# A change to a kernel

A Trainium2 kernel in Tile for eight cores. Each change is traced through the code before it is run; then its result is given, and at the end why.

## The inputs

From the reference program:

~~~python
kernel_name = 'mk_sandwich_d2_jaxref_r4_734202'
~~~

The reference program's inputs, by name, type and shape, before any split over the cores:

~~~text
L0_attn_x: bfloat16 [4, 1024, 256]
L0_attn_Wq: bfloat16 [256, 256]
L0_attn_Wk: bfloat16 [256, 256]
L0_attn_Wv: bfloat16 [256, 256]
L0_ffn_theta: bfloat16 [256, 256]
L0_ffn_phi: bfloat16 [256, 256]
L0_ffn_theta_noise: bfloat16 [256, 256]
L0_ffn_phi_noise: bfloat16 [256, 256]
L1_attn_w_qkv: bfloat16 [3, 16, 16, 256]
L1_attn_w_o: bfloat16 [256, 256]
L1_ffn_w1_w: bfloat16 [1024, 256]
L1_ffn_w1_s: bfloat16 [1024]
L1_ffn_w2_w: bfloat16 [1024, 256]
L1_ffn_w2_s: bfloat16 [1024]
L1_ffn_h1_w: bfloat16 [1024, 1024]
L1_ffn_h1_s: bfloat16 [1024]
L1_ffn_h2_w: bfloat16 [1024, 1024]
L1_ffn_h2_s: bfloat16 [1024]
L1_ffn_w3_w: bfloat16 [256, 1024]
L1_ffn_w3_s: bfloat16 [256]
~~~

## The kernel

This version passes the check below.

~~~python
import math
import ml_dtypes
import numpy as np
import concourse.bass as bass
import concourse.tile as tile
from concourse import mybir
BF = mybir.dt.bfloat16
F32 = mybir.dt.float32
ACT = mybir.ActivationFunctionType
ALU = mybir.AluOpType
AX = mybir.AxisListType
GROUPS = [list(range(8))]
SAFE = 0.92
LAG = 3
EPS = 1e-5
ALL8 = ("core_a", "core_b", "hbm")
def input_shard_spec():
    return {
        "L0_attn_x": (("core_a", "core_b"), None, None),
        "L1_ffn_w1_w": (ALL8, None),
        "L1_ffn_w2_w": (ALL8, None),
        "L1_ffn_h1_w": (ALL8, None),
        "L1_ffn_h2_w": (ALL8, None),
        "L1_ffn_w3_w": (None, ALL8),
        "L1_ffn_w1_s": (ALL8,),
        "L1_ffn_w2_s": (ALL8,),
        "L1_ffn_h1_s": (ALL8,),
        "L1_ffn_h2_s": (ALL8,),
    }
def const_table():
    t = np.zeros((2, 128, 192), np.float32)
    i = np.arange(128)
    q = np.arange(64)
    for j in range(2):
        ok = (i[None, :] <= i[:, None]) if j == 1 else (i[None, :] < i[:, None])
        t[j, :, 0:128] = np.where(ok, 0.0, -1e30)
        t[j, 0:64, 128:192] = q[:, None] <= q[None, :]
        t[j, 64:128, 128:192] = (q[:, None] <= q[None, :]) if j == 1 else (q[:, None] < q[None, :])
    return t.astype(ml_dtypes.bfloat16)
def diag_table():
    t = np.zeros((2, 128, 2, 2, 64), np.float32)
    q = np.arange(128)[:, None]
    for j in range(2):
        for b in range(2):
            k = 64 * b + np.arange(64)[None, :]
            t[j, :, b, 0] = np.where(k <= q, 0.0, -1e30)
            t[j, :, b, 1] = np.where((k <= q) if j == 1 else (k < q), 0.0, -1e30)
    return t.reshape(2, 128, 2, 128).astype(ml_dtypes.bfloat16)
def static_table():
    t = np.zeros((128, 264), np.float32)
    i = np.arange(128)
    t[:, 0:128] = np.eye(128)
    t[:, 128:256] = np.where(i[None, :] <= i[:, None], 0.0, -1e30)
    t[:, 256:264] = i[:, None] // 16 == np.arange(8)[None, :]
    return t.astype(ml_dtypes.bfloat16)
def kernel(tc, ins, outs):
    nc = tc.nc
    out = outs[0]
    V, S, P, G, D = nc.vector, nc.scalar, nc.tensor, nc.gpsimd, nc.sync
    with (
        tc.sbuf_pool(name="cst", bufs=1) as cst,
        tc.sbuf_pool(name="wk", bufs=2) as wk,
        tc.psum_pool(name="ps", bufs=1) as ps,
    ):
        def psA(shape, dt=F32, name="pa"):
            return ps.tile(shape, dt, name=name, tag="pa", bufs=3)
        def psS(shape, dt=F32, name="pS"):
            return ps.tile(shape, dt, name=name, tag="pS", bufs=2)
        def copy(eng, out, in_):
            (eng.copy if eng is S else eng.tensor_copy)(out=out, in_=in_)
        jd = D.partition_id() % 2
        jp = P.partition_id() % 2
        pid_g = G.partition_id()
        jg = pid_g % 2
        ctab = nc.inline_tensor(const_table(), name="ctab")
        stab = nc.inline_tensor(static_table(), name="stab")
        xb = cst.tile([128, 4, 2, 256], BF, name="xb")
        x_src = ins["L0_attn_x"][0].rearrange("(w p two) d -> p w two d", p=128, two=2)
        CS = cst.tile([128, 264], BF, name="CS")
        for w in range(2):
            D.dma_start(out=xb[:, 2 * w:2 * w + 2], in_=x_src[:, 2 * w:2 * w + 2])
            if w == 0:
                D.dma_start(out=CS[:], in_=stab[:])
        ang = [cst.tile([128, 2, 512], BF, name=f"ang{n}") for n in range(2)]
        D.dma_start(out=ang[1][:, 0], in_=ins["L0_ffn_phi"].rearrange("(b p) d -> p b d", p=128))
        D.dma_start(out=ang[1][:, 1], in_=ins["L0_ffn_phi_noise"].rearrange("(b p) d -> p b d", p=128))
        e0 = cst.tile([128, 4096], BF, name="e0")
        e1 = cst.tile([128, 4096], BF, name="e1")
        wqkv_n = e1[:, 2048:3584].rearrange("p (b m) -> p b m", b=6)
        D.dma_start(out=wqkv_n, in_=ins["L1_attn_w_qkv"].rearrange("q h k m -> (q h k) m").rearrange("(b p) m -> p b m", p=128))
        C = cst.tile([128, 192], BF, name="C")
        D.dma_start(out=C[:], in_=ctab[bass.ds(jd, 1)].rearrange("o p c -> (o p) c"))
        ident = CS[:, 0:128]
        mbias = [CS[:, 128:256], C[:, 0:128]]
        hmask = CS[:, 256:264]
        mask01 = C[:, 128:192]
        def load(nm, src, shape, eng, dt=BF):
            t = cst.tile(shape, dt, name=nm)
            eng.dma_start(out=t[:], in_=src)
            return t
        wqk_n = e1[:, 0:1024].rearrange("p (n b d) -> p n b d", n=2, b=2)
        S.dma_start(out=wqk_n[:, 0], in_=ins["L0_attn_Wq"].rearrange("(b p) d -> p b d", p=128))
        S.dma_start(out=wqk_n[:, 1], in_=ins["L0_attn_Wk"].rearrange("(b p) d -> p b d", p=128))
        S.dma_start(out=ang[0][:, 0], in_=ins["L0_ffn_theta"].rearrange("(b p) d -> p b d", p=128))
        S.dma_start(out=ang[0][:, 1], in_=ins["L0_ffn_theta_noise"].rearrange("(b p) d -> p b d", p=128))
        wv_n = load("wv_n", ins["L0_attn_Wv"].rearrange("(b p) d -> p b d", p=128), [128, 2, 256], S)
        wo_n = load("wo_n", ins["L1_attn_w_o"].rearrange("(b p) d -> p b d", p=128), [128, 2, 256], D)
        w12_n = cst.tile([128, 2, 256], BF, name="w12_n")
        D.dma_start(out=w12_n[:, 0], in_=ins["L1_ffn_w1_w"][:])
        D.dma_start(out=w12_n[:, 1], in_=ins["L1_ffn_w2_w"][:])
        h_n = cst.tile([128, 2, 1024], BF, name="h_n")
        D.dma_start(out=h_n[:, 0], in_=ins["L1_ffn_h1_w"][:])
        D.dma_start(out=h_n[:, 1], in_=ins["L1_ffn_h2_w"][:])
        sc_b = cst.tile([128, 6], BF, name="sc_b")
        D.dma_start(out=sc_b[:, 4:6], in_=ins["L1_ffn_w3_s"].rearrange("(b p) -> p b", p=128))
        w3_n = load("w3_n", ins["L1_ffn_w3_w"].rearrange("(b p) i -> p b i", p=128), [128, 2, 128], D)
        for n, k in enumerate(["w1_s", "w2_s", "h1_s", "h2_s"]):
            D.dma_start(out=sc_b[:, n:n + 1], in_=ins["L1_ffn_" + k].rearrange("(p b) -> p b", b=1))
        epsb = cst.tile([128, 1], F32, name="epsb")
        V.memset(epsb[:], EPS)
        floor = cst.tile([128, 1], F32, name="floor")
        V.memset(floor[:], 2.0 ** -60)
        csT = cst.tile([128, 2, 512], BF, name="csT")
        MAGIC = 12582912.0
        bia = cst.tile([128, 2], F32, name="bia")
        G.memset(bia[:, 0:1], 0.25)
        G.memset(bia[:, 1:2], MAGIC)
        S.preload_act_table_set("silu_and_others")
        lane = ["e"]
        def small(n, name):
            return wk.tile([128, n], F32, name=name, tag=f"{name}{lane[0]}", bufs=8 if lane[0] == "e" else 4)
        def mean_var(src, mv):
            st = small(6, "st")
            V.bn_stats(out=st[:], in_=src)
            V.bn_aggr(out=mv, in_=st[:])
        def rstd_of(var, n, eps=True):
            r = small(n, "rstd")
            S.activation(out=r[:], in_=var, func=ACT.Ln, bias=epsb[:] if eps else 0.0)
            S.activation(out=r[:], in_=r[:], func=ACT.Exp, scale=-0.5)
            return r
        def rstd_newton(var, n, eps=True, between=lambda n: None):
            v, y, t = (wk.tile([128, n], F32, name="nw" + c, tag="nw" + c, bufs=4) for c in "vyt")
            if eps:
                V.tensor_scalar(out=v[:], in0=var, scalar1=EPS, scalar2=None, op0=ALU.add)
                var = v[:]
            between(0)
            V.tensor_scalar(out=t[:].bitcast(mybir.dt.int32), in0=var.bitcast(mybir.dt.int32), scalar1=1, scalar2=None, op0=ALU.arith_shift_right)
            between(1)
            V.tensor_scalar(out=y[:].bitcast(mybir.dt.int32), in0=t[:].bitcast(mybir.dt.int32), scalar1=-1, scalar2=0x5F3759DF, op0=ALU.mult, op1=ALU.add)
            for i in range(2):
                between(2 + 3 * i)
                V.scalar_tensor_tensor(out=t[:], in0=y[:], scalar=-0.5, in1=y[:], op0=ALU.mult, op1=ALU.mult)
                between(3 + 3 * i)
                V.tensor_tensor(out=t[:], in0=t[:], in1=var, op=ALU.mult)
                between(4 + 3 * i)
                V.scalar_tensor_tensor(out=y[:], in0=t[:], scalar=1.5, in1=y[:], op0=ALU.add, op1=ALU.mult)
            return y
        def rstd_row(var, n, eps=True):
            assert n == 1 and eps
            v, y, t = (wk.tile([128, 1], F32, name="nr" + c, tag="nw" + c, bufs=4) for c in "vyt")
            I32 = mybir.dt.int32
            V.tensor_scalar(out=v[:], in0=var, scalar1=EPS, scalar2=256.0, op0=ALU.add, op1=ALU.mult)
            V.tensor_scalar(out=t[:].bitcast(I32), in0=v[:].bitcast(I32), scalar1=1, scalar2=None, op0=ALU.arith_shift_right)
            V.tensor_scalar(out=y[:].bitcast(I32), in0=t[:].bitcast(I32), scalar1=-1, scalar2=0x5F3759DF, op0=ALU.mult, op1=ALU.add)
            for c in (3.0, 12.0):
                V.scalar_tensor_tensor(out=t[:], in0=v[:], scalar=y[:], in1=y[:], op0=ALU.mult, op1=ALU.mult)
                V.tensor_scalar(out=y[:], in0=t[:], scalar1=c, scalar2=y[:], op0=ALU.subtract, op1=ALU.mult)
            return y
        def transpose_group(blocks, dst, eng):
            pt = psA([128, len(blocks), 128], BF, name="wtp")
            for i, b in enumerate(blocks):
                P.transpose(out=pt[:, i], in_=b, identity=ident)
            copy(eng, dst, pt[:])
        wqkT = e1[:, 1024:2048].rearrange("p (n b d) -> p n b d", n=2, b=2)
        A = cst.tile([128, 2, 256], BF, name="A")
        xn = e0[:, 0:2048].rearrange("p (w s d) -> p w s d", s=2, w=4)
        xnT = e0[:, 2048:4096].rearrange("p (k s q) -> p k s q", k=2, s=2)
        GT = cst.tile([128, 2, 512], BF, name="GT")
        xo = cst.tile([128, 4, 256], BF, name="xo")
        mv0 = cst.tile([128, 8, 2], F32, name="mv0")
        ta, tu = ([wk.tile([128, 512], F32, name=f"ang_{c}", tag="f2k", bufs=4) for _ in range(2)] for c in "au")
        def stat(hf, i):
            mean_var(xb[:, 2 * hf + i // 2, i % 2], mv0[:, 4 * hf + i])
        def norm(hf, r0):
            for i in range(4):
                V.tensor_scalar(out=xn[:, 2 * hf + i // 2, i % 2], in0=xb[:, 2 * hf + i // 2, i % 2],
                                scalar1=mv0[:, 4 * hf + i, 0:1], scalar2=r0[:, 4 * hf + i:4 * hf + i + 1], op0=ALU.subtract, op1=ALU.mult)
        def xpose(hf):
            for s in range(2):
                transpose_group([xn[:, 2 * hf + w, s, 128 * k:128 * (k + 1)] for k in range(2) for w in range(2)],
                                xnT[:, :, s, 256 * hf:256 * hf + 256].rearrange("p k (w q) -> p k w q", w=2), S)
        def turns(n, eng):
            if eng is S:
                S.activation(out=ta[n][:], in_=ta[n][:], func=ACT.Identity, scale=1.0 / (2 * math.pi), bias=bia[:, 0:1] if n == 0 else 0.0)
                S.activation(out=tu[n][:], in_=ta[n][:], func=ACT.Identity, bias=bia[:, 1:2])
            else:
                V.tensor_scalar(out=ta[n][:], in0=ta[n][:], scalar1=1.0 / (2 * math.pi), scalar2=0.0 if n else 0.25, op0=ALU.mult, op1=ALU.add)
                V.tensor_scalar(out=tu[n][:], in0=ta[n][:], scalar1=MAGIC, scalar2=None, op0=ALU.add)
        def angle(n):
            V.scalar_tensor_tensor(out=ta[n][:], in0=tu[n][:], scalar=-MAGIC, in1=ta[n][:], op0=ALU.add, op1=ALU.subtract)
        def gram(hf):
            for jb in range(2):
                pG = psA([128, 256], name="pG")
                for ib in range(2):
                    P.matmul(out=pG[:], lhsT=A[:, ib, 128 * jb:128 * (jb + 1)],
                             rhs=xnT[:, ib, bass.ds(jp, 1), 256 * hf:256 * (hf + 1)].rearrange("p o q -> p (o q)"), start=ib == 0, stop=ib == 1)
                copy(S if jb else V, GT[:, jb, 256 * hf:256 * (hf + 1)], pG[:])
        ET = mybir.EngineType
        wqkvT = cst.tile([128, 2, 768], BF, name="wqkvT")
        absG = e1[:, 3584:4096]
        ok8 = cst.tile([8, 2], BF, name="ok8")
        G.memset(ok8[:, 1:2], 1.0)
        safe_i = cst.tile([1, 1], mybir.dt.int32, name="safe_i")
        gmax = cst.tile([8, 1], F32, name="gmax")
        def qkvT():
            for k in range(2):
                transpose_group([wqkv_n[:, b, 128 * k:128 * (k + 1)] for b in range(6)], wqkvT[:, k].rearrange("p (b q) -> p b q", b=6), S)
        def grams():
            pg = psA([128, 4, 128], name="pgram")
            for b in range(4):
                for k in range(2):
                    P.matmul(out=pg[:, b], lhsT=wqkvT[:, k, 128 * b:128 * (b + 1)], rhs=wqkvT[:, k, 128 * b:128 * (b + 1)], start=k == 0, stop=k == 1)
            S.activation(out=absG, in_=pg[:].rearrange("p b q -> p (b q)"), func=ACT.Abs)
        def bound():
            pr = psA([8, 512], name="prow")
            P.matmul(out=pr[:], lhsT=hmask, rhs=absG, start=True, stop=True)
            V.tensor_reduce(out=gmax[:], in_=pr[:], axis=AX.X, op=ALU.max)
            V.tensor_scalar(out=ok8[:, 0:1], in0=gmax[:], scalar1=SAFE, scalar2=None, op0=ALU.is_le)
        def safety():
            pc = psA([1, 1], name="pcnt")
            P.matmul(out=pc[:], lhsT=ok8[:, 0:1], rhs=ok8[:, 1:2], start=True, stop=True)
            V.tensor_copy(out=safe_i[:], in_=pc[:])
        hm = cst.tile([128, 8, 128], BF, name="hm")
        peh = [cst.tile([128, 8, 128], BF, name=f"peh{n}") for n in range(2)]
        kT = [cst.tile([128, 2, 2, 128], BF, name=f"kT{t}") for t in range(4)]
        va = [cst.tile([128, 2, 16, 17], BF, name=f"va{t}") for t in range(4)]
        with tc.manual_schedule(engines={ET.Activation, ET.Pool, ET.DVE, ET.PE}):
            for n in range(2):
                G.memset(peh[n][:], 0.0)
            for t in range(4):
                G.memset(va[t][:], 1.0)
            for n in range(2):
                transpose_group([wqk_n[:, n, ib, 128 * db:128 * (db + 1)] for db in range(2) for ib in range(2)],
                                wqkT[:, n].rearrange("p a (b q) -> p (a b) q", b=2), S)
            for n in range(2):
                G.tensor_tensor(out=ta[n][:], in0=ang[n][:, 0], in1=ang[n][:, 1], op=ALU.add)
            G.tensor_copy(out=hm[:], in_=hmask.unsqueeze(2).to_broadcast([128, 8, 128]))
            G.tensor_copy(out=xo[:], in_=xb[:, :, bass.ds(jg, 1)].rearrange("p w o d -> p w (o d)"))
            for i in range(8):
                stat(i // 4, i % 4)
            r0 = rstd_newton(mv0[:, :, 1], 8)
            for ib in range(2):
                pA = psA([128, 256])
                for db in range(2):
                    P.matmul(out=pA[:], lhsT=wqkT[:, 0, db, 128 * ib:128 * (ib + 1)], rhs=wqkT[:, 1, db], start=db == 0, stop=db == 1)
                S.mul(out=A[:, ib], in_=pA[:], mul=1.0 / 16)
            turns(0, S)
            qkvT()
            norm(0, r0)
            norm(1, r0)
            xpose(0)
            xpose(1)
            grams()
            angle(0)
            turns(1, V)
            angle(1)
            S.activation(out=tu[0][:], in_=ta[0][:], func=ACT.Sin, scale=-6.283185)
            gram(0)
            bound()
            S.activation(out=csT[:, :, 256:512], in_=ta[1][:].rearrange("p (b o) -> p b o", b=2), func=ACT.Sin, scale=-6.283185)
            G.tensor_scalar(out=csT[:, :, 0:256], in0=tu[0][:].rearrange("p (b o) -> p b o", b=2), scalar1=-1.0, scalar2=None, op0=ALU.add)
            S.preload_act_table_set("natural_log_exp_and_others")
            gram(1)
            safety()
        safe = nc.values_load(safe_i[:], min_val=0, max_val=8)
        made = {}
        def once(shape, dt, name):
            if name not in made:
                made[name] = cst.tile(shape, dt, name=name)
            return made[name]
        def body(guard):
            lane[0] = "a"
            def centre(dst, src, eng, nm):
                for b in range(2):
                    mv = once([128, 2], F32, name=f"cm_{nm}{b}")
                    mean_var(src[b], mv[:])
                    eng.tensor_scalar(out=dst[b], in0=src[b], scalar1=mv[:, 0:1], scalar2=None, op0=ALU.subtract)
            def post_ln(src, res, dst, var_extra=None, rstd=rstd_of, evac=False):
                mv = small(2, "mv")
                mean_var(src, mv[:])
                if evac:
                    e = wk.tile([128, 256], F32, name="evac", tag=f"z{lane[0]}", bufs=1)
                    S.copy(out=e[:], in_=src)
                    src = e[:]
                if var_extra is not None:
                    V.tensor_tensor(out=mv[:, 1:2], in0=mv[:, 1:2], in1=var_extra, op=ALU.add)
                r = rstd(mv[:, 1:2], 1, eps=var_extra is None)
                V.scalar_tensor_tensor(out=dst, in0=src, scalar=r[:], in1=res, op0=ALU.mult, op1=ALU.add)
            def pre_norm_T(x, dst, eng, rstd=rstd_of):
                mv = small(2, "mv")
                mean_var(x, mv[:])
                r = rstd(mv[:, 1:2], 1)
                xnb = wk.tile([128, 256], BF, name="xnb", tag=f"xnb{lane[0]}", bufs=2 if lane[0] == "a" else 1)
                V.tensor_scalar(out=xnb[:], in0=x, scalar1=mv[:, 0:1], scalar2=r[:], op0=ALU.subtract, op1=ALU.mult)
                transpose_group([xnb[:, 128 * k:128 * (k + 1)] for k in range(2)], dst, eng)
            x2 = [once([128, 256], F32, name=f"x2_{t}") for t in range(4)]
            x2kv = [once([128, 2, 2, 2, 64], BF, name=f"x2kv{t}") for t in range(4)]
            xs = [once([128, 2, 128], BF, name=f"xs{t}") for t in range(4)]
            xall = [once([128, 8, 256], BF, name=f"xall{t}") for t in range(4)]
            kvc, own = {}, {}
            def layer0(t):
                nk = 128 * (t + 1)
                sp = psS([128, 2, 512])
                for s in range(2):
                    for k in range(2):
                        P.matmul(out=sp[:, s, 0:nk], lhsT=GT[:, k, 128 * t:128 * (t + 1)], rhs=xnT[:, k, s, 0:nk], start=k == 0, stop=k == 1)
                        if k == 0:
                            P.matmul(out=sp[:, s, nk - 128:nk], lhsT=ident, rhs=mbias[s], start=False, stop=False, skip_group_check=True)
                nm = wk.tile([128, 1], F32, name="nm", bufs=4)
                V.tensor_reduce(out=nm[:], in_=sp[:, :, 0:nk], axis=AX.XY, op=ALU.max, negate=True)
                yield
                pr = wk.tile([128, 2, 512], BF, name="pr")
                sm = wk.tile([128, 1], F32, name="sm", bufs=4)
                S.activation(out=pr[:, :, 0:nk], in_=sp[:, :, 0:nk], func=ACT.Exp, bias=nm[:], accum_out=sm[:])
                yield
                prT = wk.tile([128, 2, 4, 128], BF, name="prT")
                pt = psA([128, 2, 4, 128], BF, name="prt")
                for s in range(2):
                    for w in range(t + 1):
                        P.transpose(out=pt[:, s, w], in_=pr[:, s, 128 * w:128 * (w + 1)], identity=ident)
                for s in range(2):
                    copy(V if s else S, prT[:, s, 0:t + 1], pt[:, s, 0:t + 1])
                yield
                U = wk.tile([128, 2, 128], BF, name="U", tag=f"U{t}", bufs=1)
                pu = psA([128, 2, 128], name="pu")
                for db in range(2):
                    for s in range(2):
                        for w in range(t + 1):
                            P.matmul(out=pu[:, db], lhsT=xn[:, w, s, 128 * db:128 * (db + 1)], rhs=prT[:, s, w],
                                     start=(s == 0 and w == 0), stop=(s == 1 and w == t))
                copy(S, U[:], pu[:])
                yield
                py = ps.tile([128, 256], F32, name="py", tag="pa", bufs=3)
                for db in range(2):
                    P.matmul(out=py[:], lhsT=U[:, db], rhs=wv[:, db], start=db == 0, stop=db == 1)
                se = wk.tile([128, 1], F32, name="se", bufs=4)
                V.tensor_scalar(out=se[:], in0=sm[:], scalar1=sm[:], scalar2=EPS, op0=ALU.mult, op1=ALU.mult)
                x1 = wk.tile([128, 256], F32, name="x1", bufs=4)
                post_ln(py[:], xo[:, t], x1[:], var_extra=se[:], evac=True)
                yield
                x1T = wk.tile([128, 2, 128], BF, name="x1T", tag=f"x1T{t}", bufs=1)
                pre_norm_T(x1[:], x1T[:], S)
                yield
                pf = psS([128, 512], name="pf")
                for k in range(2):
                    P.matmul(out=pf[:], lhsT=x1T[:, k], rhs=csT[:, k], start=k == 0, stop=k == 1)
                sq = wk.tile([128, 512], F32, name="sq", tag="f2k", bufs=4)
                S.activation(out=sq[:], in_=pf[:], func=ACT.Square)
                z = wk.tile([128, 256], F32, name="z", tag=f"z{lane[0]}", bufs=1)
                V.tensor_tensor(out=z[:], in0=sq[:, 0:256], in1=sq[:, 256:512], op=ALU.add)
                S.activation(out=z[:], in_=z[:], func=ACT.Ln, bias=floor[:])
                S.activation(out=z[:], in_=z[:], func=ACT.Exp, scale=0.5)
                yield
                mv = small(2, "mv")
                mean_var(z[:], mv[:])
                r = rstd_of(mv[:, 1:2], 1)
                x2s = wk.tile([128, 256], F32, name="x2s", bufs=4)
                V.scalar_tensor_tensor(out=x2s[:], in0=z[:], scalar=r[:], in1=x1[:], op0=ALU.mult, op1=ALU.add)
                sh = wk.tile([128, 1], F32, name="sh", bufs=4)
                V.tensor_tensor(out=sh[:], in0=mv[:, 0:1], in1=r[:], op=ALU.mult)
                yield
                pre_norm_T(x2s[:], xs[t][:], S)
                with tc.collective(replica_groups=GROUPS, shared_outs=[xall[t][:]], sems=1, stream=f"xc{t}") as cc:
                    inc = cc.remote_dma_broadcast_einops(
                        xall[t][:], xs[t][:].rearrange("p k q -> p (k q)"), remote_sem=cc.sems[0], repeat="R p f -> S p R f")
                    cc.wait_inc(cc.sems[0], inc, acquire=[xall[t][:]])
                own[t] = V.tensor_copy(out=x2kv[t][:, :, :, 0], in_=xs[t][:].rearrange("p k (b q) -> p k b q", b=2))
                yield
                kvc[t] = G.tensor_copy(out=x2kv[t][:, :, :, 1],
                              in_=xall[t][:].rearrange("p (a j) f -> p a j f", j=2)[:, bass.ds(pid_g // 2, 1), bass.ds(1 - jg, 1)].rearrange("p a j (k b q) -> p (a j k) b q", k=2, b=2))
                with tc.issue_after(kvc[1 if t else 0].ins):
                    G.tensor_scalar(out=x2[t][:], in0=x2s[:], scalar1=sh[:], scalar2=None, op0=ALU.subtract)
                yield
            wo_c, woT = (a[:, 0].rearrange("p (b d) -> p b d", b=2) for a in ang)
            send = once([128, 22, 128], BF, name="send")
            wall12 = once([128, 8, 4, 128], BF, name="wall12")
            wall = once([128, 8, 18, 128], BF, name="wall")
            w3_s, w3_c = (a[:, 1, 0:256].rearrange("p (b q) -> p b q", b=2) for a in ang)
            def wtp(blocks, dst, eng):
                pt = ps.tile([128, len(blocks), 128], BF, name="wtp2", tag="acc", bufs=1)
                for i, b in enumerate(blocks):
                    P.transpose(out=pt[:, i], in_=b, identity=ident)
                copy(eng, dst, pt[:])
            scf = once([128, 6], F32, name="scf")
            def weights():
                V.tensor_copy(out=scf[:], in_=sc_b[:])
                V.tensor_scalar(out=w12_n[:, 0], in0=w12_n[:, 0], scalar1=scf[:, 0:1], scalar2=None, op0=ALU.mult)
                V.tensor_scalar(out=w12_n[:, 1], in0=w12_n[:, 1], scalar1=scf[:, 1:2], scalar2=0.5, op0=ALU.mult, op1=ALU.mult)
                for n in range(2):
                    V.tensor_scalar(out=h_n[:, n], in0=h_n[:, n], scalar1=scf[:, 2 + n:3 + n], scalar2=None, op0=ALU.mult)
                wtp([wo_n[:, b, 128 * k:128 * (k + 1)] for k in range(2) for b in range(2)],
                    wo_c.rearrange("p k (b q) -> p (k b) q", b=2), S)
                centre([woT[:, b] for b in range(2)], [wo_c[:, b] for b in range(2)], G, "wo")
                yield
                wtp([w12_n[:, n, 128 * k:128 * (k + 1)] for n in range(2) for k in range(2)], send[:, 0:4], V)
                yield
                for n in range(2):
                    wtp([h_n[:, n, 128 * k:128 * (k + 1)] for k in range(8)], send[:, 4 + 8 * n:12 + 8 * n], V if n else S)
                    yield
                for b in range(2):
                    S.activation(out=w3_s[:, b], in_=w3_n[:, b], func=ACT.Copy, scale=scf[:, 4 + b:5 + b])
                wtp([w3_s[:, b] for b in range(2)], w3_c, S)
                mv3 = once([128, 2], F32, name="mv3")
                mean_var(w3_c.rearrange("p b q -> p (b q)"), mv3[:])
                G.tensor_scalar(out=send[:, 20:22], in0=w3_c, scalar1=mv3[:, 0:1], scalar2=None, op0=ALU.subtract)
                yield
            if guard:
                dbias = once([128, 2, 128], BF, name="dbias")
                D.dma_start(out=dbias[:], in_=nc.inline_tensor(diag_table(), name="dtab")[bass.ds(jd, 1)].rearrange("o p b k -> (o p) b k"))
            x3 = [once([128, 256], F32, name=f"x3_{t}") for t in range(4)]
            x3T = [once([128, 2, 256], BF, name=f"x3T{t}") for t in range(2)]
            qms = {}
            last_exp = [None]
            def qkv_q(t):
                pq = psA([128, 2, 128], name="pq")
                for T in range(2):
                    for k in range(2):
                        P.matmul(out=pq[:, T], lhsT=wqkvT[:, k, 128 * T:128 * (T + 1)], rhs=xs[t][:, k], start=k == 0, stop=k == 1)
                qs = wk.tile([128, 2, 128], BF, name="qs")
                V.tensor_scalar(out=qs[:], in0=pq[:], scalar1=0.25, scalar2=None, op0=ALU.mult)
                qms[t] = qm = wk.tile([128, 2, 8, 128], BF, name="qm")
                for T in range(2):
                    (G if t == 3 or t == 2 and T else V).tensor_tensor(out=qm[:, T], in0=hm[:], in1=qs[:, T].unsqueeze(1).to_broadcast([128, 8, 128]), op=ALU.mult)
            def qkv_k(t):
                pk = psA([128, 2, 256], name="pk")
                for T in range(2):
                    for k in range(2):
                        P.matmul(out=pk[:, T], lhsT=wqkvT[:, k, 256 + 128 * T:256 + 128 * (T + 1)],
                                 rhs=x2kv[t][:, k].rearrange("p b s q -> p (b s q)"), start=k == 0, stop=k == 1)
                copy(V, kT[t][:].rearrange("p T b q -> p T (b q)"), pk[:])
            def qkv_v(t):
                pv = psA([128, 2, 256], name="pv")
                for b in range(2):
                    for k in range(2):
                        P.matmul(out=pv[:, b], lhsT=x2kv[t][:, k, b].rearrange("p s q -> p (s q)"), rhs=wqkvT[:, k, 512:768], start=k == 0, stop=k == 1)
                copy(S if t < 2 else V, va[t][:, :, :, 0:16], pv[:].rearrange("p b (h c) -> p b h c", c=16))
            def finish_a(t, acc):
                rc = wk.tile([128, 16], F32, name="rc")
                V.reciprocal(out=rc[:], in_=acc[:, :, 16])
                at = wk.tile([128, 16, 16], BF, name="at")
                V.tensor_tensor(out=at[:], in0=acc[:, :, 0:16], in1=rc[:].unsqueeze(2).to_broadcast([128, 16, 16]), op=ALU.mult)
                return at[:].rearrange("p h c -> p (h c)")
            accs, ats, pend = {}, {}, []
            def acc_of(t):
                if t not in accs:
                    accs[t] = ps.tile([128, 16, 17], F32, name="acc", tag="acc", bufs=1)
                return accs[t]
            def scores(t, kb, T):
                half = kb == 2 * t + 1
                q0 = 64 if half else 0
                sp = psS([128, 8, 128], name="sp")
                for g in range(2):
                    P.matmul(out=sp[:, 4 * g:4 * g + 4, q0:128], lhsT=kT[kb // 2][:, T, kb % 2],
                             rhs=qms[t][:, T, 4 * g:4 * g + 4, q0:128], start=True, stop=True)
                pe = peh[T] if half else wk.tile([128, 8, 128], BF, name="pe", bufs=4)
                last_exp[0] = S.activation(out=pe[:, :, q0:128], in_=sp[:, :, q0:128], func=ACT.Exp)
                if kb >= 2 * t:
                    V.tensor_tensor(out=pe[:, :, q0:q0 + 64], in0=pe[:, :, q0:q0 + 64],
                                    in1=mask01.unsqueeze(1).to_broadcast([128, 8, 64]), op=ALU.mult)
                pend.append((t, kb, T, pe))
            def values():
                t, kb, T, pe = pend.pop(0)
                acc = acc_of(t)
                for h in range(8):
                    P.matmul(out=acc[:, 8 * T + h], lhsT=pe[:, h], rhs=va[kb // 2][:, kb % 2, 8 * T + h],
                             start=kb == 0 and T == 0 and h == 0, stop=kb == 2 * t + 1, skip_group_check=True)
                if kb == 2 * t + 1 and T:
                    ats[t] = finish_a(t, acc)
            def attend_max(t, hooks):
                qm, nb, n, acc = qms[t], 2 * t + 2, 0, acc_of(t)
                for T in range(2):
                    for h in range(8):
                        sp = psS([128, 8, 128], name="sp")
                        for kb in range(nb):
                            P.matmul(out=sp[:, kb], lhsT=qm[:, T, h], rhs=kT[kb // 2][:, T, kb % 2], start=True, stop=kb < 2 * t)
                            if kb >= 2 * t:
                                P.matmul(out=sp[:, kb], lhsT=ident, rhs=dbias[:, kb % 2], start=False, stop=True)
                        nm = wk.tile([128, 1], F32, name="nm", bufs=4)
                        V.tensor_reduce(out=nm[:], in_=sp[:, 0:nb], axis=AX.XY, op=ALU.max, negate=True)
                        pe, pT = (wk.tile([128, 8, 128], BF, name="pe", bufs=4) for _ in range(2))
                        last_exp[0] = S.activation(out=pe[:, 0:nb], in_=sp[:, 0:nb], func=ACT.Exp, bias=nm[:])
                        pt = psA([128, 8, 128], BF, name="pt")
                        for kb in range(nb):
                            P.transpose(out=pt[:, kb], in_=pe[:, kb], identity=ident)
                        V.tensor_copy(out=pT[:, 0:nb], in_=pt[:, 0:nb])
                        for kb in range(nb):
                            P.matmul(out=acc[:, 8 * T + h], lhsT=pT[:, kb], rhs=va[kb // 2][:, kb % 2, 8 * T + h],
                                     start=T == h == kb == 0, stop=kb == nb - 1, skip_group_check=True)
                        if n in hooks:
                            hooks[n]()
                        n += 1
                        yield
                ats[t] = finish_a(t, acc)
            def attend(t, hooks):
                for n, (kb, T) in enumerate([(kb, T) for kb in range(2 * t + 2) for T in range(2)]):
                    scores(t, kb, T)
                    if len(pend) > 2:
                        values()
                    if n in hooks:
                        hooks[n]()
                    yield
                while t == 3 and pend:
                    values()
            def finish_b(t, atf, rstd=rstd_of):
                aT = wk.tile([128, 2, 128], BF, name="aT")
                transpose_group([atf[:, 128 * k:128 * (k + 1)] for k in range(2)], aT[:], V)
                po = psA([128, 256], name="po")
                for k in range(2):
                    P.matmul(out=po[:], lhsT=aT[:, k], rhs=woT[:, k], start=k == 0, stop=k == 1)
                post_ln(po[:], x2[t][:], x3[t][:], rstd=rstd)
            def finish_c(t, rstd=rstd_of):
                pre_norm_T(x3[t][:], x3T[t // 2][:, :, 128 * (t % 2):128 * (t % 2) + 128], V, rstd=rstd)
            hs = [e[:].rearrange("p (k q) -> p k q", k=8) for e in (e1, e0, e1)]
            def gate(rs, t0, t1):
                n, m = 128 * (t1 - t0), len(rs)
                c0, q0 = 128 * t0, 128 * (t0 % 2)
                p12 = psA([128, 2, m, n], name="p12")
                pp = [p12[:, i] for i in range(2)]
                for i in range(2):
                    for j, r in enumerate(rs):
                        for k in range(2):
                            P.matmul(out=pp[i][:, j], lhsT=wall12[:, r, 2 * i + k], rhs=x3T[t0 // 2][:, k, q0:q0 + n], start=k == 0, stop=k == 1)
                a = wk.tile([128, m, n], F32, name="th", tag="f2k", bufs=4)
                S.activation(out=a[:], in_=pp[0], func=ACT.Tanh, scale=0.5)
                V.scalar_tensor_tensor(out=a[:], in0=a[:], scalar=1.0, in1=pp[0], op0=ALU.add, op1=ALU.mult)
                V.tensor_tensor(out=hs[0][:, rs[0]:rs[0] + m, c0:c0 + n], in0=pp[1], in1=a[:], op=ALU.mult)
            def hidden(n, rs, t0, t1):
                w, m = 128 * (t1 - t0), len(rs)
                c0 = 128 * t0
                ph = psS([128, m, w], name="ph")
                for j, r in enumerate(rs):
                    for k in range(8):
                        P.matmul(out=ph[:, j], lhsT=wall[:, r, 8 * n + k], rhs=hs[n][:, k, c0:c0 + w], start=k == 0, stop=k == 7)
                return S.activation(out=hs[n + 1][:, rs[0]:rs[0] + m, c0:c0 + w], in_=ph[:], func=ACT.Gelu)
            def groups(n):
                return [list(range(i, i + n)) for i in range(0, 8, n)]
            N = rstd_row
            def attn_main():
                qkv_q(0)
                qkv_q(1)
                for t in range(2):
                    qkv_k(t)
                    qkv_v(t)
                yield
                for t in range(4):
                    hooks = {}
                    if t:
                        b, c = ((2, 5), (2, 11), (2, 8))[t - 1]
                        hooks[b] = lambda t=t: finish_b(t - 1, ats[t - 1], rstd=N)
                        hooks[c] = lambda t=t: finish_c(t - 1, rstd=N)
                    if 0 < t < 3:
                        for n, f in zip(((1, 3, 6), (0, 4, 8))[t - 1], (qkv_q, qkv_k, qkv_v)):
                            hooks[n] = lambda f=f, t=t: f(t + 1)
                    if t == 2:
                        with tc.issue_after(last_exp[0].ins):
                            S.preload_act_table_set("exp_and_others")
                    if t >= 2:
                        for n, rs in zip((6, 7, 9, 10) if t == 2 else (1, 3, 5, 6), groups(2)):
                            hooks[n] = lambda rs=rs, t=t: gate(rs, t - 2, t - 1)
                    yield from (attend_max if guard else attend)(t, hooks)
            wv = once([128, 2, 256], BF, name="wv")
            centre([wv[:, b] for b in range(2)], [wv_n[:, b] for b in range(2)], G, "wv")
            wgen, agen = weights(), attn_main()
            first, second = [[layer0(t) for t in p] for p in ((0, 1), (2, 3))]
            def last_send():
                return [i for i in nc.cur_bb.bb.instructions if 'RemoteDMA' in type(i).__name__ and i.engine == ET.Pool][-1]
            def share(dst, src, stream):
                with tc.issue_after(last_send()), tc.collective(replica_groups=GROUPS, shared_outs=[dst[:]], sems=1, stream=stream) as cc:
                    inc = cc.remote_dma_broadcast_einops(
                        dst[:].rearrange("p r b q -> p r (b q)"), src.rearrange("p b q -> p (b q)"), remote_sem=cc.sems[0], repeat="R p f -> S p R f")
                    cc.wait_inc(cc.sems[0], inc, acquire=[dst[:]])
            tile_of = {g: t for t, g in enumerate(first + second)}
            n = 0
            while first or second:
                for group in (first, second if n >= LAG else []):
                    for g in list(group):
                        lane[0] = tile_of[g]
                        if next(g, g) is g:
                            group.remove(g)
                    if n == 8 and group is first:
                        share(wall12, send[:, 0:4], "w12")
                n += 1
                lane[0] = "w"
                if n <= 2:
                    with tc.high_priority(offset=-400):
                        next(wgen)
                if n == 9:
                    with tc.issue_after(own[1].ins):
                        for _ in wgen:
                            pass
                lane[0] = "a"
                if not first:
                    for _ in range(4):
                        next(agen)
            lane[0] = "a"
            share(wall, send[:, 4:22], "wr")
            for _ in agen:
                pass
            with tc.issue_after(last_exp[0].ins):
                S.preload_act_table_set("gelu_and_others")
            g2, g4 = groups(2), groups(4)
            hidden(0, g2[0], 0, 2)
            finish_b(3, ats[3], rstd=N)
            for rs in g2[:2]:
                gate(rs, 2, 3)
            hidden(0, g2[1], 0, 2)
            finish_c(3, rstd=N)
            for rs in g2[2:]:
                gate(rs, 2, 3)
            hidden(0, g2[2], 0, 2)
            hidden(0, g2[3], 0, 2)
            for rs in g2:
                gate(rs, 3, 4)
                hidden(1, rs, 0, 2)
            gat = [xb[:].rearrange("p w two d -> p (w two) d"), h_n[:].rearrange("p n (b d) -> p (n b) d", d=256)]
            gat += [once([128, 8, 256], BF, name=f"gat{t}")[:] for t in (2, 3)]
            def last_mm(t, pf, ks):
                for k in ks:
                    P.matmul(out=pf[:], lhsT=hs[2][:, k, 128 * t:128 * (t + 1)], rhs=wall[:, k, 16:18].rearrange("p b q -> p (b q)"), start=k == 0, stop=k == 7)
            def last(t, rstd, pf=None):
                if pf is None:
                    pf = psA([128, 256], name="pf3")
                    last_mm(t, pf, range(8))
                o = wk.tile([128, 256], BF, name="o", bufs=4)
                post_ln(pf[:], x3[t][:], o[:], rstd=rstd)
                with tc.collective(replica_groups=GROUPS, shared_outs=[gat[t]], sems=1, stream=f"gc{t}") as cc:
                    inc = cc.remote_dma_broadcast_einops(gat[t], o[:], remote_sem=cc.sems[0], repeat="R p f -> S p R f")
                    cc.wait_inc(cc.sems[0], inc, acquire=[gat[t]])
                dst = out.rearrange("b (w p two) d -> w p b two d", p=128, two=2)[t]
                D.dma_start(out=dst, in_=gat[t].rearrange("p (b two) d -> p b two d", two=2))
            for i, rs in enumerate(g2):
                hidden(0, rs, 2, 4)
                if i < 2:
                    last(i, rstd_row)
            for rs in g4:
                hidden(1, rs, 2, 3)
            pf = None
            for i, rs in enumerate((range(4), (4, 5), (6, 7))):
                if i == 2:
                    pf = psA([128, 256], name="pf3")
                    last_mm(3, pf, range(4))
                g = hidden(1, list(rs), 3, 4)
                if i == 0:
                    last(2, rstd_row)
            last_mm(3, pf, range(4, 8))
            with tc.issue_after(g.ins):
                S.preload_act_table_set("natural_log_exp_and_others")
            last(3, rstd_of, pf)
        with tc.If(safe == 8, preferred_fallthrough_block=True) as cmp:
            with tc.block(schedule_with_timeline_sim=True):
                body(False)
        with cmp.Else():
            body(True)
~~~

## The check

Each version is built for the chip and then run in the instruction-level simulator with its race detector on. The run must end, and the outputs must be finite and agree with the reference within bounds. A version can fail by a data race, a semaphore race, a deadlock, NaN or inf, wrong values, a read of memory that it has not written, or a refusal by the build. The simulator fills memory that was never written with NaN and refuses most reads of bytes that still belong to an earlier tile. Tile gives a tile its slot at its first write; tiles of one tag take their slots in the order in which the code first writes them, while other ready work may be reordered; a deadlock over slots is found when the kernel is built.

## Change 1, to the kernel above

~~~diff
--- before.py
+++ after.py
@@ -11,7 +11,7 @@
 AX = mybir.AxisListType
 GROUPS = [list(range(8))]
 SAFE = 0.92
-LAG = 3
+LAG = 4
 EPS = 1e-5
 ALL8 = ("core_a", "core_b", "hbm")
 def input_shard_spec():
~~~

### Trace

1. The diff has one hunk: `LAG = 3` becomes `LAG = 4`. The constant is read only in `for group in (first, second if n >= LAG else [])`. It moves the emission of `layer0(2)` and `layer0(3)` one pass later. No shape, bank, tag or semaphore count is edited. The `once` buffers affected are those that these generators write: `xs[2]`, `xs[3]`, `xall[2..3]`, `x2kv[2..3]`, `x2[2..3]`.

2. The `yield` lines of `layer0` follow: `nm` (1), `pr`/`sm` (2), `prT` (3), `U` (4), `x1` (5), `x1T` (6), `z` (7), `sh` (8), `own[t]` (9), `kvc[t]` with `x2[t]` (10). An eleventh `next` returns the sentinel and `group.remove(g)` runs. So `xs[t]` and the own half of `x2kv[t]` are written in call 9, and the peer half `x2kv[t][:, :, :, 1]` and `x2[t]` in call 10.

3. Tiles 0 and 1 start in pass n=0. Call 9 falls in n=8, call 10 in n=9 and removal in n=10, whatever LAG is. `if not first` is therefore first true at the end of pass 10, and each pass from there runs `next(agen)` four times.

4. Tiles 2 and 3 make call c in pass LAG + c - 1. At LAG 3, call 9 is pass 11, call 10 is pass 12 and removal is pass 13. At LAG 4 these are passes 12, 13 and 14.

5. Does the weight path suffer? `next(wgen)` is called at counter n = 1 and 2, `share(wall12, ...)` runs in pass 8 after the first group, and the rest of `wgen` runs at n == 9 behind `own[1]`. `own[1]` is set in pass 8 by the first group, and `send[:, 0:4]` by the second `next(wgen)`. All are independent of LAG, so this path is intact. `kvc[1 if t else 0]` for t=2 also names an instruction from pass 9.

6. `attn_main` yields once after `qkv_q(0)`, `qkv_q(1)` and the k/v projections of tiles 0 and 1. `attend(0)` then yields 4 times, `attend(1)` 8 times, `attend(2)` 12 times. Numbering the nexts: 1 is the prologue, 2 to 5 are t=0, 6 to 13 are t=1 with trip n = next - 6. Pass 10 takes nexts 1-4, pass 11 takes 5-8, pass 12 takes 9-12, pass 13 takes 13-16.

7. Does anything in t=1 need tile 2? The hook line is `zip(((1, 3, 6), (0, 4, 8))[t - 1], (qkv_q, qkv_k, qkv_v))` with `f(t + 1)`. For t=1: trip 1 calls `qkv_q(2)` at next 7 (pass 11), trip 3 calls `qkv_k(2)` at next 9 (pass 12), trip 6 calls `qkv_v(2)` at next 12 (pass 12).

8. At LAG 3, `xs[2]` is written in pass 11 before that pass reaches its `next(agen)` calls, and `kvc[2]` in pass 12 likewise. Both needs are met in the very pass where they arise, with no slack.

9. At LAG 4, pass 11 gives tile 2 only call 8, ending at `sh`. Then next 7 emits `P.matmul(out=pq[:, T], lhsT=wqkvT[...], rhs=xs[t][:, k], ...)` with t=2. The only writer, `pre_norm_T(x2s[:], xs[t][:], S)`, is emitted in pass 12. `xs` comes from `once`, which allocates but never fills, so no earlier line writes it.

10. Could dependency tracking repair the order? It follows accesses in the order traced: the later write becomes a write after this read, so it cannot feed the matmul. The read meets bytes that nothing has written.

11. `qkv_k(2)` in pass 12 has a second such read: call 9 has written `x2kv[2][..., 0]`, but `x2kv[2][..., 1]` comes from `kvc[2]` in pass 13. The matmul reads both halves through `"p b s q -> p (b s q)"`; `qkv_v(2)` at next 12 does too. For tile 3, `qkv_q(3)` is at next 14 in pass 13, after call 9 of pass 12, and `qkv_k(3)` at next 18 in pass 14, after call 10 of pass 13; these hold.

12. Weighing: the read of `xs[2]` precedes its sole write in code order in both branches of `tc.If`, whatever the schedule. NaN spreading into `pq` would be its consequence, later than the read itself. A build stop over the slot, since it is assigned at the first write, is a lesser possibility. The forecast is a failure by reading never-written memory, at `qkv_q(2)`.

Verdict before the run: it reads memory that it has not written, or goes out of bounds (chance of passing: 3 in 100).

### Result

The version read memory that it had not written, or went out of bounds.

~~~text
concourse.bass_interp.WorkerFailure: Worker process crashed during simulation: 1 (exit code 1), 2 (exit code 1), 3 (exit code 1), 4 (exit code 1), 5 (exit code 1), 6 (exit code 1), 7 (exit code 1), 8 (exit code 1)
Worker 1 raised RuntimeError: Attempt to read data for sbuf tensor xs2_364 (id: 67) accessed memory that's uninitialized
(The other workers' errors are in this exception's `raised`, and on stderr.)
~~~

## Trying a fix

Step 9 found it: `xs2_364` in the message of worker 1 is `xs[2]`, read by `qkv_q(2)` too early; step 11 names the same slip for `x2kv[2]`. A repair must start `agen` one pass later, tied to `LAG`, which mends all three reads.

~~~diff
--- before.py
+++ after.py
@@ -600,5 +600,5 @@
                             pass
                 lane[0] = "a"
-                if not first:
+                if n >= LAG + 8:
                     for _ in range(4):
                         next(agen)
~~~

With `n` already incremented, `n >= LAG + 8` first holds in pass 11. Next 7 then follows call 9 of tile 2 in pass 12, and nexts 9 and 12 follow call 10 in pass 13. Tile 3 is served earlier than its reads in pass 14 and later. The new risk is the wider stagger between the two tile pairs, over PSUM slots or collective order; the `pS` tiles overlap no more than before, so this weighs little. Chance of passing: 91 in 100.

The patched version passed the check.

The pass confirms the later start of `agen`; the patched version was not run on a chip. The patch cures the traced order and keeps `LAG = 4`. It gives up the four `next(agen)` calls of pass 10 beside `layer0`, also in the `Else` arm, whose reads were already in order. Calling the three tile 2 projections on later trips would mend the order too, so a repair need not start `agen` later. With `LAG = 1` the new condition would let `qkv_k(1)` precede `kvc[1]`.

## Why change 1 failed

Tile derives dependencies from the order in which accesses are traced, so a tile from `once` holds data for a reader only if its writer was traced first. Before the change nothing tied the start of `agen` to the second group: `if not first` looks at the first group alone. A lag of three passes happened to place the writes just ahead of the reads.

A chip would be harmed too, by the code: the query projection of tile 2 would use whatever bytes the slot held. Not run on a chip.

The trace in hindsight. Step 9 decided it, and the run bore it out. Step 12 is false in saying that the read precedes the write in both branches of `tc.If`. In the `Else` arm `attend_max` yields 16 times a tile, so trip 1 of t=1, which calls `qkv_q(2)`, is next 19 in pass 14, after the write of pass 12; only the arm that runs `attend` reads too early. The message settles the doubt of step 12 about a build stop: the kernel built and the simulator refused the read. The second fault, in the same arm, on `x2kv[2][..., 1]` (step 11), is not the one that the printed message names. The patched version lacks it as well, since next 9 now falls in pass 13, after that pass has traced `kvc[2]`.

To carry over. When a constant shifts one Python generator against another that reads its tiles, count the `next` calls of both and check that each write is traced before its first read, because Tile derives dependencies from traced order.
